# A change to a kernel

A Trainium2 kernel in raw Bass. Each change is traced through the code before it is run; then its result is given, and at the end why.

## The inputs

From the reference program:

~~~python
kernel_name = 'mk_prb_d1_jaxref_r8_fab4a4'
_drawn_inputs = setup_inputs
def setup_inputs(seed: int=0):
    np.random.seed(seed)
    _w = jnp.asarray
    def _L0_attn_setup():
        import jax, jax.numpy as jnp
        import numpy as np
        EPS = 1e-08
        GROUPS = 128
        def log_g(x):
            return jnp.where(x >= 0, jnp.log(jax.nn.relu(x) + 0.5 + EPS), -jax.nn.softplus(-x) + EPS)
        def grouped_linear(x, W):
            B, S, D = x.shape
            G = W.shape[0]
            xg = x.reshape(B, S, G, D // G)
            y = jnp.einsum('bsgi,goi->bsgo', xg, W)
            return y.reshape(B, S, -1)
        def parallel_scan_log(log_coeffs, log_values):
            a_star = jnp.cumsum(log_coeffs + EPS, axis=1)
            log_h0_plus_b_star = jax.lax.cumlogsumexp(log_values - a_star, axis=1)
            return jnp.exp(a_star + log_h0_plus_b_star)
        key = jax.random.key(seed)
        k_x, k_f, k_i, k_h = jax.random.split(key, 4)
        B, S, D, H = (4, 1024, 128, 128)
        din_g, dout_g = (D // GROUPS, H // GROUPS)
        fan_in = din_g
        bound = 1.0 / np.sqrt(fan_in)
        x_t = jax.random.normal(k_x, (B, S, D), dtype=jnp.float32)
        Wf = jax.random.uniform(k_f, (GROUPS, dout_g, din_g), jnp.float32, -bound, bound)
        Wi = jax.random.uniform(k_i, (GROUPS, dout_g, din_g), jnp.float32, -bound, bound)
        Wh = jax.random.uniform(k_h, (GROUPS, dout_g, din_g), jnp.float32, -bound, bound)
        return {'x_t': x_t, 'Wf': Wf, 'Wi': Wi, 'Wh': Wh}
    _L0_attn_in = _L0_attn_setup()
    def _L0_ffn_setup():
        import jax, jax.numpy as jnp
        import numpy as np
        TOP_K = 2
        key = jax.random.key(seed)
        ks = jax.random.split(key, 5)
        B, T, D, F, E = (4, 256, 128, 512, 8)
        s = 0.02
        return {'x': jax.random.normal(ks[0], (B, T, D), jnp.float32), 'gate_w': jax.random.normal(ks[1], (D, E), jnp.float32) * s, 'w1': jax.random.normal(ks[2], (E, D, F), jnp.float32) * s, 'w3': jax.random.normal(ks[3], (E, D, F), jnp.float32) * s, 'w2': jax.random.normal(ks[4], (E, F, D), jnp.float32) * s}
    _L0_ffn_in = _L0_ffn_setup()
    _d = {'L0_attn_x_t': _L0_attn_in['x_t'], 'L0_attn_Wf': _L0_attn_in['Wf'], 'L0_attn_Wi': _L0_attn_in['Wi'], 'L0_attn_Wh': _L0_attn_in['Wh'], 'L0_ffn_gate_w': _L0_ffn_in['gate_w'], 'L0_ffn_w1': _L0_ffn_in['w1'], 'L0_ffn_w3': _L0_ffn_in['w3'], 'L0_ffn_w2': _L0_ffn_in['w2']}
    _x0 = _d['L0_attn_x_t']
    _d['L0_attn_x_t'] = jax.random.normal(jax.random.fold_in(jax.random.key(seed), 1), (8, 256, 128), dtype=_x0.dtype)
    del _x0
    return _d
def setup_inputs(seed=0):
    import zlib
    import numpy as np
    out = dict(_drawn_inputs(seed))
    spreads = {}
    factors = {'L0_ffn_gate_w': 8.0,
     'L0_ffn_w1': 8.0,
     'L0_ffn_w3': 8.0,
     'L0_ffn_w2': 8.0,
     'L0_attn_Wf': 6.197,
     'L0_attn_Wi': 5.353}
    for name, (base, spread) in spreads.items():
        noise = np.random.default_rng([zlib.crc32(name.encode()), seed]).standard_normal(out[name].shape)
        drawn = base * np.exp(spread * noise) if base else spread * noise
        out[name] = jnp.asarray(drawn.astype(out[name].dtype))
    for name, factor in factors.items():
        out[name] = (out[name] * factor).astype(out[name].dtype)
    return out
~~~

## The kernel

This version passes the check below. Parts that the changes do not touch are left out, as marked.

~~~python
import math
from contextlib import ExitStack
import concourse.bass as bass
from concourse import mybir
ALU = mybir.AluOpType
ACT = mybir.ActivationFunctionType
AX = mybir.AxisListType
F32 = mybir.dt.float32
F16 = mybir.dt.float16
BF16 = mybir.dt.bfloat16
I32 = mybir.dt.int32
F32R = mybir.dt.float32r
P = 128
TOP_K = 2
LN_EPS = 1e-5
EPS = 1e-8
LOOP = 4
MASKED = -3.0e38
# ... lines 19 to 28 stand in the diff
    B, S, D = x.shape
    E, _, F = w1.shape
    T = B * S
    NT = T // P
    FC = F // P
    NSET = TOP_K * NT
    NB = T * TOP_K // P + E - 1
    assert D == P and T <= 2 ** 11 and 2 * LOOP < NB and S == 2 * P
    ROW = D + TOP_K
    GROUP = 8
# ... lines 39 to 44 stand in the diff
    y_rows = nc.dram_tensor("y_rows", [(TOP_K * NT + NB) * P, D], F32).ap()
    with ExitStack() as ctx:
        def sb(name, shape, dt=F32):
            return ctx.enter_context(nc.sbuf_tensor(name, shape, dt))
        def sem(name):
# ... lines 50 to 59 stand in the diff
        tiny = sb("tiny", [P, 1])
        quarter = sb("quarter", [P, 1])
        half = sb("half", [P, 1])
        ident = sb("ident", [P, P])
        before = sb("before", [P, P], BF16)
        ones = sb("ones", [P, P], BF16)
        expert_worth = sb("expert_worth", [P, E])
        rounder = sb("rounder", [P, E])
# ... lines 68 to 74 left out
        xs = sb("xs", [P, NT, D])
        xn = sb("xn", [P, NT, ROW])
        stats = sb("stats", [P, NT, 6])
        moments = sb("moments", [P, NT, 2])
# ... lines 79 to 81 left out
        rstd = sb("rstd", [P, NT])
        shift = sb("shift", [P, NT])
        masked = sb("masked", [P, NT, E])
        best_worth = sb("best_worth", [P, NT])
        is_choice = sb("is_choice", [P, TOP_K, NT, E], BF16)
        top_logit = sb("top_logit", [P, NT])
        gap = sb("gap", [P, NT])
        first_block = sb("first_block", [P, E + 1])
# ... lines 90 to 96 stand in the diff
        empty = sb("empty", [P, NB])
        dest_a = sb("dest_a", [P, NB])
        index = sb("index", [P, NB, 2], I32)
        passed = sb("passed", [1, NB, E])
        expert_f = sb("expert_f", [1, NB])
# ... lines 102 to 107 stand in the diff
            sb(f"{what}_seq", [P, S]) for what in ("turn1", "turn2", "relu2", "lift", "keep", "value", "h"))
        xg = sb("xg", [P, AHEAD, ROW])
# ... lines 110 to 121 stand in the diff
        hT_of = [hT_ps] * (NB - 1) + [gate_ps[NB % 2]]
        y_of = [y_ps] * (NB - 1) + [up_ps[NB % 2][:, 0:P]]
        logits_ps, earlier_ps, total_ps = (bank[n][:, 0:NT * E] for n in (4, 5, 6))
        inverse_ps = bank[7][:, 0:2 * NB]
        any1, second1 = inverse_ps[:, 0:NB], inverse_ps[:, NB:2 * NB]
        def spare(n, at, *shape):
            ap, dims = bank[n][:, at:at + math.prod(shape)], "abc"[:len(shape)]
# ... lines 129 to 140 stand in the diff
        block_no_ready = sem("block_no_ready")
        numbers_ready = sem("numbers_ready")
        consts_zero = sem("consts_zero")
        consts_ready = sem("consts_ready")
        wh_ready = sem("wh_ready")
        stats_ready = sem("stats_ready")
        moments_ready = sem("moments_ready")
# ... lines 148 to 154 stand in the diff
        xnT_by_act = sem("xnT_by_act")
        xnT_by_dve = sem("xnT_by_dve")
# ... lines 157 to 159 left out
        totals_ready = sem("totals_ready")
        earlier_ready = sem("earlier_ready")
# ... lines 162 to 167 stand in the diff
        slot_share_ready = sem("slot_share_ready")
# ... lines 169 to 171 left out
        index_step = sem("index_step")
# ... lines 173 to 181 stand in the diff
        sure_step = sem("sure_step")
# ... lines 183 to 188 left out
        h_ps_ready = sem("h_ps_ready")
# ... lines 190 to 195 stand in the diff
        up_done = sem("up_done")
# ... lines 197 to 203 left out
        y_back = [[sem(f"y_back{k}_{q}") for q in range(4)] for k in range(TOP_K)]
        first_added = sem("first_added")
        out_ready = sem("out_ready")
        out_stored = sem("out_stored")
# ... lines 208 to 228 stand in the diff
                          ).then_inc(y_back[k][q], 16)
# ... lines 230 to 232 left out
        def _(sp):
            def weights_in(m, g):
                experts = slice(2 * g, 2 * g + 2)
                if m == W2:
# ... lines 237 to 259 stand in the diff
            for q in range(4):
                y_load(sp, 0, q)
            for q in range(4):
                sp.wait_ge(out_ready, q + 1)
                sp.dma_start(out_rows[:, q * QT:(q + 1) * QT, :], base[:, q * QT:(q + 1) * QT, :]
                             ).then_inc(out_stored, 16)
            sp.wait_ge(out_stored, 64)
        @block.gpsimd
        def _(pool):
# ... lines 269 to 272 left out
            nc.gpsimd.memset(ident[:, :], 0.0).then_inc(consts_zero, 1)
# ... lines 274 to 279 stand in the diff
            nc.gpsimd.affine_select(out=before[:, :], in_=before[:, :], compare_op=ALU.is_gt, fill=0.0,
                                    base=0, pattern=[[1, P]], channel_multiplier=-1).then_inc(consts_ready, 1)
            nc.gpsimd.memset(keep_going[:, :, 0:1], 0.0).then_inc(consts_ready, 1)
            nc.gpsimd.memset(first_block[:, 0:1], 0.0).then_inc(consts_ready, 1)
            nc.gpsimd.memset(rounder[:, :], ROUND).then_inc(consts_ready, 1)
            nc.gpsimd.memset(tiny[:, :], TINY).then_inc(consts_ready, 1)
            nc.gpsimd.memset(quarter[:, :], 0.25).then_inc(consts_ready, 1)
            nc.gpsimd.memset(half[:, :], 0.5 * (1.0 + EPS)).then_inc(consts_ready, 1)
            for tile, pattern, start, per_partition in (
                    (expert_worth[:, :], [[-1, E]], E, 0), (token_no1[:, :], [[0, TOP_K], [1, NT]], 1, NT),
# ... lines 290 to 303 stand in the diff
                need(pool, slot_share_ready, b - AHEAD)
                nc.gpsimd.indirect_dma_start(
                    xg[:, j, :], None, xn_rows, bass.IndirectOffsetOnAxis(ap=index[:, b, 0:1], axis=0)
                ).then_inc(gathered[j], 16)
            def scatter(b):
                need(pool, yb_ready, b)
# ... lines 310 to 318 stand in the diff
                gather(b)
# ... lines 320 to 325 left out
            scatter(NB - 2)
# ... lines 327 to 384 stand in the diff
                nc.scalar.activation(relu2[:, :], xnT[:, seq], ACT.Relu, scale=twice_wh[:, :]).then_inc(cand_ready, 1)
            def update_gate(r):
                need(act, diff_ready, r)
                need(act, h_seq_ready, r - 1)
                nc.scalar.activation(turn1[:, :], f_part[:, bass.ds(r * S, S)], ACT.Tanh, scale=0.5
                                     ).then_inc(turn1_ready, 1)
                act.wait_ge(turn1_ready, r + 1)
                nc.scalar.activation(lift[:, :], turn1[:, :], ACT.Identity, bias=quarter[:, :], scale=0.25
                                     ).then_inc(update_ready, 1)
                nc.scalar.activation(keep_seq[:, :], turn1[:, :], ACT.Identity, bias=half[:, :],
                                     scale=-0.5 * (1.0 + EPS)).then_inc(update_ready, 1)
            def xg_high(c):
                need(act, xgT_ps_ready, c)
                need(act, up_done, c - 2)
                nc.scalar.activation(xg_hi[:, c % 2, :], xgT_ps, ACT.Copy).then_inc(xg_hi_ready, 1)
            def gate(c):
                need(act, gate_done, c)
                need(act, hb_ready, c - 2)
                nc.scalar.activation(silu[:, c % 2, :], gate_ps[c % 2][:, :], ACT.Silu).then_inc(silu_ready, 1)
            def turned_h(c):
                need(act, hT_ps_ready, c)
# ... lines 406 to 422 stand in the diff
            for b in range(NB - AHEAD, NB):
# ... lines 424 to 427 left out
        def _(dve):
            def stats_of(h):
                for t in range(h * HT, (h + 1) * HT):
                    if t % QT == 0:
                        dve.wait_ge(x_in[t // QT], 16)
                    nc.vector.bn_stats(stats[:, t, :], xs[:, t, :]).then_inc(stats_ready, 1)
            def moments_of(h):
                for t in range(h * HT, (h + 1) * HT):
                    dve.wait_ge(stats_ready, t + 1)
                    nc.vector.bn_aggr(moments[:, t, :], stats[:, t, :]).then_inc(moments_ready, 1)
                dve.wait_ge(moments_ready, (h + 1) * HT)
                nc.vector.tensor_scalar(var[:, h * HT:(h + 1) * HT], moments[:, h * HT:(h + 1) * HT, 1], LN_EPS,
                                        None, ALU.add).then_inc(var_ready, 1)
            def inverse_std():
                dve.wait_ge(root_ready, 2)
                nc.vector.reciprocal(rstd[:, :], root[:, :]).then_inc(rstd_step, 1)
                dve.wait_ge(rstd_step, 1)
                nc.vector.tensor_tensor(newton[:, :], rstd[:, :], rstd[:, :], ALU.mult).then_inc(rstd_step, 1)
                dve.wait_ge(rstd_step, 2)
                nc.vector.scalar_tensor_tensor(out=newton[:, :], in0=var[:, :], scalar=-0.5, in1=newton[:, :],
                                               op0=ALU.mult, op1=ALU.mult).then_inc(rstd_step, 1)
                dve.wait_ge(rstd_step, 3)
                nc.vector.scalar_tensor_tensor(out=rstd[:, :], in0=newton[:, :], scalar=1.5, in1=rstd[:, :],
                                               op0=ALU.add, op1=ALU.mult).then_inc(rstd_step, 1)
# ... lines 452 to 475 stand in the diff
            for k, logits, top in ((0, logits_ps.rearrange("p (t e) -> p t e", e=E), top_logit[:, :]),
                                   (1, masked[:, :, :], next_logit)):
                nc.vector.tensor_reduce(top, logits, AX.X, ALU.max).then_inc(routing_step, 1)
# ... lines 479 to 487 stand in the diff
                dve.wait_ge(routing_step, 5 * k + 3)
                nc.vector.tensor_reduce(best_worth[:, :], worth, AX.X, ALU.max).then_inc(routing_step, 1)
                dve.wait_ge(routing_step, 5 * k + 4)
                nc.vector.tensor_tensor(is_choice[:, k, :, :], worth, bcast(best_worth[:, :], [[1, NT], [0, E]]),
                                        ALU.is_equal).then_inc(choice_ready, 1)
                if k == 0:
                    dve.wait_ge(choice_ready, 1)
                    nc.vector.scalar_tensor_tensor(out=flat(masked[:, :, :]), in0=flat(is_choice[:, 0, :, :]),
# ... lines 496 to 501 stand in the diff
            nc.vector.tensor_copy(run_add[:, :, 1:NT], totals[:, :, 0:NT - 1]).then_inc(base_step, 1)
            dve.wait_ge(place_step, 1)
            nc.vector.tensor_scalar(count_up, count, (P - 1) / (2 * P), ROUND, ALU.add, ALU.add
                                    ).then_inc(place_step, 1)
            dve.wait_ge(base_step, 2)
            nc.vector.tensor_tensor_scan(tile_base[:, :, :].rearrange("p e t -> p (e t)"),
                                         keep_going[:, :, :].rearrange("p e t -> p (e t)"),
                                         run_add.rearrange("p e t -> p (e t)"), 0.0, ALU.mult,
                                         ALU.add).then_inc(base_step, 1)
            dve.wait_ge(place_step, 2)
            nc.vector.tensor_tensor_scan(first_block[:, 1:E + 1], count_up, rounder[:, :], 0.0, ALU.add,
                                         ALU.subtract).then_inc(place_step, 1)
# ... lines 514 to 541 left out
            nc.vector.tensor_tensor(in_block[:, :, :, :], in_block[:, :, :, :], bcast(token_no1[:, :], blocks_at),
                                    ALU.mult).then_inc(in_block_ready, 1)
            dve.wait_ge(slot_ready, 2)
            for n in range(NG):
                g = (n + NG // 2) % NG
                nc.vector.tensor_tensor(in_row[:, g, :, :], row_no[:, :, :],
                                        bcast(slot_row[:, :], [[0, P], [1, GROUP]], g * GROUP), ALU.is_equal
                                        ).then_inc(in_row_ready, 1)
            nc.vector.tensor_tensor(passed[:, :, :], bcast(block_no[0:1, :], [[1, NB], [0, E]]),
                                    bcast(first_block[0:1, 0:E], [[0, NB], [1, E]]), ALU.is_ge).then_inc(expert_step, 1)
            dve.wait_ge(expert_step, 1)
            nc.vector.tensor_reduce(expert_f[:, :], passed[:, :, :], AX.X, ALU.add).then_inc(expert_step, 1)
# ... lines 554 to 568 stand in the diff
                                           op0=ALU.is_equal, op1=ALU.mult).then_inc(index_step, 1)
# ... lines 570 to 574 left out
            def shares_from(c):
                j, count = c % AHEAD, min(LOOP, NB - c)
                for n in range(count):
                    landed(dve, gathered, c + n)
                need(dve, yb_ready, c + count - 1 - AHEAD)
                nc.vector.tensor_tensor(first_share[:, 0:count], xg[:, j:j + count, D], is_first[:, c:c + count],
                                        ALU.mult).then_inc(slot_share_step, 1)
# ... lines 582 to 589 stand in the diff
            def gated(c):
                need(dve, up_done, c)
                need(dve, silu_ready, c)
                need(dve, hT_ps_ready, c - 2)
                nc.vector.tensor_tensor(hb[:, c % 2, :], silu[:, c % 2, :], up_ps[c % 2][:, :], ALU.mult
                                        ).then_inc(hb_ready, 1)
            def result(c):
                need(dve, y_ps_ready, c)
                landed(dve, scattered, c - AHEAD)
                need(dve, slot_share_ready, c)
                nc.vector.tensor_scalar(yb[:, c % AHEAD, :], y_of[c], slot_share[:, c % AHEAD:c % AHEAD + 1], None,
                                        ALU.mult).then_inc(yb_ready, 1)
            def sure(r, n):
                dve.wait_ge(log_ready, 2)
                seq, part = bass.ds(r * S, S), (f_part, i_part)[n]
                nc.vector.scalar_tensor_tensor(out=part[:, seq], in0=xnT[:, seq], scalar=gru_cols[:, n:n + 1],
                                               in1=part[:, seq], op0=ALU.mult, op1=ALU.min).then_inc(sure_step, 1)
# ... lines 607 to 615 left out
            def scanned(r):
                dve.wait_ge(mix_ready, r + 1)
                dve.wait_ge(update_ready, 2 * r + 2)
                nc.vector.scalar_tensor_tensor(out=value_seq[:, :], in0=value_seq[:, :], scalar=1.0,
                                               in1=lift[:, :], op0=ALU.add, op1=ALU.mult).then_inc(value_ready, 1)
                dve.wait_ge(value_ready, r + 1)
                need(dve, h_ps_ready, r - 1)
                nc.vector.tensor_tensor_scan(h_seq[:, :], keep_seq[:, :], value_seq[:, :], 0.0, ALU.mult, ALU.add
                                             ).then_inc(h_seq_ready, 1)
            def added(r):
                dve.wait_ge(h_ps_ready, r + 1)
                tiles = bass.ds(r * (S // P), S // P)
# ... lines 628 to 640 stand in the diff
                if beside(c, 1) is not None:
# ... lines 642 to 644 left out
                if beside(c, 2) is not None:
# ... lines 646 to 653 stand in the diff
            result(NB - 1)
            dve.wait_ge(base_ready, B)
            for q in range(4):
                tiles = slice(q * QT, (q + 1) * QT)
                for k in range(TOP_K):
# ... lines 659 to 661 left out
                    nc.vector.tensor_tensor(base[:, tiles, :], base[:, tiles, :], y_back_at[k][:, tiles, :], ALU.add
                                            ).then_inc(out_ready if k == 1 else first_added, 1)
        @block.tensor
        def _(pe):
# ... lines 666 to 672 stand in the diff
                        for _ in range(WARM_LOOP):
# ... lines 674 to 706 stand in the diff
                pe.wait_ge(choice_ready, k + 1)
# ... lines 708 to 716 stand in the diff
                pe.wait_ge(in_row_ready, n + 1)
                for j in range(GROUP):
                    first, end = n == 0 and j == 0, n == NG - 1 and j == GROUP - 1
                    parts = 2 if g >= NG // 2 else 1
                    last = nc.tensor.matmul(inverse_ps[:, 0:parts * NB], in_row[:, g, :, j],
                                            bcast(in_block[:, g, :, :], [[0, parts], [GROUP, NB]], j),
                                            start=first, stop=end)
            last.then_inc(inverse_ready, 1)
            def weights_of(name, first, count):
                regs = [pe.alloc_register(f"{name}_at{n}") for n in range(count)]
                pe.reg_load(regs, expert_at[0:1, bass.ds(first, count)])
# ... lines 728 to 751 stand in the diff
                    need(pe, hT_ready, c - 1)
                for f in range(FC):
                    last = nc.tensor.transpose(hT_of[c][:, f * P:(f + 1) * P], hb[:, c % 2, f * P:(f + 1) * P],
                                               ident[:, :])
                last.then_inc(hT_ps_ready, 1)
            def down(c, at):
                j = c % 2
                if c == 0:
                    pe.wait_ge(w2_in, 16 * (E // 2))
# ... lines 761 to 763 left out
                for f in range(FC):
                    last = nc.tensor.matmul(y_of[c], hT[:, j, f * P:(f + 1) * P], w2_sb[:, bass.ds(at + f * D, D)],
                                            start=(f == 0), stop=(f == FC - 1))
                last.then_inc(y_ps_ready, 1)
            def turn_seq(r):
                pe.wait_ge(h_seq_ready, r + 1)
                for t in range(S // P):
                    last = nc.tensor.transpose(h_ps[:, t * P:(t + 1) * P], h_seq[:, t * P:(t + 1) * P], ident[:, :])
                last.then_inc(h_ps_ready, 1)
            def pe_block(c, weights_at):
                if c > 1:
                    turn_h(c - 2)
                if c > 2:
# ... lines 777 to 783 stand in the diff
            pe.wait_ge(expert_ready, 1)
            weights_at += weights_of("first", 0, LOOP + 2)
            stay_warm(WARM_BLOCKS, 6)
            pe.wait_ge(index_ready, 1)
            turn_x(0)
            for c in range(NB):
                if c >= LOOP and c % LOOP == 0 and len(weights_at) < NB:
                    at = len(weights_at)
# ... lines 792 to 818 left out
~~~

## The check

Each version is built for the chip and then run in the instruction-level simulator with its race detector on. The run must end, and the outputs must be finite and agree with the reference within bounds. A version can fail by a data race, a semaphore race, a deadlock, NaN or inf, wrong values, a read of memory that it has not written, or a refusal by the build. The simulator fills memory that was never written with NaN and refuses most reads of bytes that still belong to an earlier tile. The race detector takes semaphore waits and drains, with what follows from them, as order. Queue order serves between TensorE's matmuls and transposes, except in the row-tile case below; on another engine it does not order a compute instruction's write after an earlier compute instruction's read, whatever the distance. It also counts as data races, when nothing orders them, two engines on one PSUM bank and 32-partition quadrant, reads included; two matmuls from different row tiles of one tiling mode into one bank and quadrant; and two Pool instructions in which different Q7 cores both read or both write the same 16 partitions, the cores being counted from each operand's start partition. A wait on an engine's compute instruction covers its earlier compute instructions. Most reads of SBUF or PSUM bytes last written under another tensor's name are refused, padding included.

## Change 1, to the kernel above

~~~diff
--- before.py
+++ after.py
@@ -19,10 +19,9 @@
 ROUND = 1.5 * 2 ** 23
 TINY = 2.0 ** -60
 WARM_LOOP = 8
-WARM_START = 43
-WARM_CHOICE = (10, 8)
-WARM_INVERSE = 46
-WARM_BLOCKS = 8
+WARM_CHOICE = (10, 4)
+WARM_INVERSE = 24
+WARM_BLOCKS = 16
 def bcast(ap, pattern, offset=0):
     return bass.AP(ap.tensor, ap.offset + offset, [list(ap.ap[0])] + pattern)
 def mixed_layer(nc, x, Wf, Wi, Wh, gate_w, w1, w3, w2, out):
@@ -39,6 +38,7 @@
     NG = NSET // GROUP
     AHEAD = 16
     EARLY = 10
+    PLAIN = 8
     x_rows = x.rearrange("b (h p) d -> p (b h) d", p=P)
     out_rows = out.rearrange("b (h p) d -> p (b h) d", p=P)
     xn_rows = nc.dram_tensor("xn_rows", [T, ROW], F32).ap()
@@ -50,10 +50,12 @@
             return ctx.enter_context(nc.semaphore(name))
         W1, W3, W2 = 0, 1, 2
         HI, LO = 0, 1
+        w13_sb = sb("w13_sb", [P, 2 * E * F])
         split = sb("split", [P, 2, 2 * E * F], F32R)
-        raw = split[:, LO, :].bitcast(F32)
         w2_sb = sb("w2_sb", [P, E * F])
         gate_sb = sb("gate_sb", [P, E])
+        gate_mid = sb("gate_mid", [P, E])
+        means = sb("means", [P, P])
         gru_cols = sb("gru_cols", [P, 3])
         half_wh = sb("half_wh", [P, 1])
         twice_wh = sb("twice_wh", [P, 1])
@@ -90,7 +92,8 @@
         tile_base = sb("tile_base", [P, E, NT])
         slot_block = sb("slot_block", [P, NSET], F16)
         slot_row = sb("slot_row", [P, NSET], F16)
-        in_row = sb("in_row", [P, NG, P, GROUP], F16)
+        in_row = split[:, LO, 2 * E * F - NG * P * GROUP // 2:].bitcast(F16).rearrange(
+            "p (g r j) -> p g r j", g=NG, r=P)
         in_block = sb("in_block", [P, NG, NB, GROUP], F16)
         second = sb("second", [P, NB])
         is_first = sb("is_first", [P, NB])
@@ -102,6 +105,7 @@
         expert_at = sb("expert_at", [1, NB], I32)
         xnT = sb("xnT", [P, T])
         f_part = sb("f_part", [P, T])
+        xT = f_part
         i_part = sb("i_part", [P, T])
         base = xn[:, :, 0:D]
         turn1, turn2, relu2, lift, keep_seq, value_seq, h_seq = (
@@ -110,12 +114,13 @@
         first_share = sb("first_share", [P, LOOP])
         xg_hi = sb("xg_hi", [P, 2, P], F32R)
         xg_lo = sb("xg_lo", [P, 2, P], F32R)
+        xgT = sb("xgT", [P, 2, P])
         silu = sb("silu", [P, 2, F])
         hb = sb("hb", [P, 2, F])
         hT = sb("hT", [P, 2, F])
         slot_share = sb("slot_share", [P, AHEAD])
         yb = sb("yb", [P, AHEAD, D])
-        y_back_at = [raw[:, k * T:(k + 1) * T].rearrange("p (t d) -> p t d", d=D) for k in range(TOP_K)]
+        y_back_at = [w13_sb[:, k * T:(k + 1) * T].rearrange("p (t d) -> p t d", d=D) for k in range(TOP_K)]
         bank = [ctx.enter_context(nc.psum_tensor(f"bank{n}", [P, 512], F32)) for n in range(8)]
         gate_ps, up_ps, hT_ps = bank[0:2], bank[2:4], bank[4]
         xgT_ps, y_ps, h_ps = bank[5][:, 0:P], bank[6][:, 0:P], bank[7][:, 0:S]
@@ -129,12 +134,15 @@
             if len(shape) == 1:
                 return ap
             return ap.rearrange(f"p ({' '.join(dims)}) -> p {' '.join(dims)}", **dict(zip(dims, shape)))
-        hits, worth, next_logit = spare(0, 0, NT, E), spare(0, NT * E, NT, E), spare(0, 2 * NT * E, NT)
-        run_add, count, count_up = spare(1, 0, E, NT), spare(1, NT * E, E), spare(1, NT * E + E, E)
-        place_in, place_of = spare(2, 0, NT, E), spare(2, NT * E, NT, E)
-        picked, place = spare(3, 0, TOP_K, NT, E), spare(3, TOP_K * NT * E, NSET)
+        ONE = NT * E
+        gate_mean = spare(5, ONE, E)
+        hits, worth, next_logit = spare(4, ONE, NT, E), spare(4, 2 * ONE, NT, E), spare(4, 3 * ONE, NT)
+        run_add, count, count_up = spare(6, ONE, E, NT), spare(6, 2 * ONE, E), spare(6, 2 * ONE + E, E)
+        place_in, place_of = spare(5, 2 * ONE, NT, E), spare(5, 3 * ONE, NT, E)
+        picked, place = spare(7, 2 * ONE, TOP_K, NT, E), spare(6, 3 * ONE, NSET)
         x_in = [sem(f"x_in{q}") for q in range(4)]
         cols_in = sem("cols_in")
+        gate_in = sem("gate_in")
         raw_in = [[sem(f"raw_in{m}_{g}") for g in range(E // 2)] for m in range(2)]
         w2_in = sem("w2_in")
         row_up_ready = sem("row_up_ready")
@@ -148,7 +156,11 @@
         var_ready = sem("var_ready")
         root_ready = sem("root_ready")
         rstd_step = sem("rstd_step")
-        xn_by_dve = sem("xn_by_dve")
+        xT_ps_ready = sem("xT_ps_ready")
+        xT_ready = sem("xT_ready")
+        gate_mean_ready = sem("gate_mean_ready")
+        gate_mid_ready = sem("gate_mid_ready")
+        xn_by_pool = sem("xn_by_pool")
         xn_by_act = sem("xn_by_act")
         xn_stored = sem("xn_stored")
         xnT_ps_ready = sem("xnT_ps_ready")
@@ -162,6 +174,7 @@
         place_step = sem("place_step")
         base_step = sem("base_step")
         slot_ready = sem("slot_ready")
+        gap_step = sem("gap_step")
         gap_ready = sem("gap_ready")
         share_ready = sem("share_ready")
         slot_share_step = sem("slot_share_step")
@@ -173,9 +186,9 @@
         index_ready = sem("index_ready")
         expert_step = sem("expert_step")
         expert_ready = sem("expert_ready")
+        hi_by_dve = sem("hi_by_dve")
         hi_by_act = sem("hi_by_act")
-        lo_by_pool = sem("lo_by_pool")
-        lo_by_dve = sem("lo_by_dve")
+        lo_ready = sem("lo_ready")
         open_ready = sem("open_ready")
         log_ready = sem("log_ready")
         cand_ready = sem("cand_ready")
@@ -190,6 +203,7 @@
         base_ready = sem("base_ready")
         gathered = [sem(f"gathered{j}") for j in range(AHEAD)]
         xgT_ps_ready = sem("xgT_ps_ready")
+        xgT_ready = sem("xgT_ready")
         xg_hi_ready = sem("xg_hi_ready")
         xg_lo_ready = sem("xg_lo_ready")
         gate_done = sem("gate_done")
@@ -208,21 +222,26 @@
         block = ctx.enter_context(nc.Block())
         QT = NT // 4
         HT = NT // 2
-        NCONST = 12
+        NCONST = 13
         def need(eng, what, c):
             if c >= 0:
                 eng.wait_ge(what, c + 1)
         def landed(eng, what, c):
             if c >= 0:
                 eng.wait_ge(what[c % len(what)], 16 * (c // len(what) + 1))
-        FIRST = 3
+        FIRST = 5
         def beside(c, phase):
             at = c - FIRST - phase
             return at // LOOP if 0 <= at < B * LOOP and at % LOOP == 0 else None
         def piece(m, g):
             return slice((m * E + 2 * g) * F, (m * E + 2 * g + 2) * F)
         PIECES = [(m, g) for g in range(E // 2) for m in (W1, W3)]
-        LO_BY_POOL = 5
+        SOON = 2
+        def x_taken(eng, c):
+            if c < PLAIN:
+                need(eng, xgT_ready, c)
+            else:
+                need(eng, xg_lo_ready, c - PLAIN)
         def y_load(eng, k, q):
             rows = y_rows[k * T:(k + 1) * T, :].rearrange("(p t) d -> p t d", p=P)
             eng.dma_start(y_back_at[k][:, q * QT:(q + 1) * QT, :], rows[:, q * QT:(q + 1) * QT, :]
@@ -237,23 +256,17 @@
                     sp.dma_start(w2_sb[:, 2 * g * F:(2 * g + 2) * F].rearrange("p (e c d) -> p e c d", e=2, c=FC),
                                  w2[experts].rearrange("e (c p) d -> p e c d", p=P)).then_inc(w2_in, 16)
                 else:
-                    sp.dma_start(raw[:, piece(m, g)].rearrange("p (e f) -> p e f", e=2),
+                    sp.dma_start(w13_sb[:, piece(m, g)].rearrange("p (e f) -> p e f", e=2),
                                  (w1, w3)[m][experts].rearrange("e p f -> p e f")).then_inc(raw_in[m][g], 16)
             for q in range(4):
                 sp.dma_start(xs[:, q * QT:(q + 1) * QT, :], x_rows[:, q * QT:(q + 1) * QT, :]).then_inc(x_in[q], 16)
             weights_in(W1, 0)
             weights_in(W3, 0)
-            sp.dma_start(gate_sb[:, :], gate_w).then_inc(cols_in, 16)
             for n, src in enumerate((Wf, Wi, Wh)):
                 sp.dma_start(gru_cols[:, n:n + 1], src.rearrange("g o i -> g (o i)")).then_inc(cols_in, 16)
             for m, g in PIECES[2:]:
                 weights_in(m, g)
-            weights_in(W2, 0)
-            sp.wait_ge(xn_by_dve, 3)
-            sp.wait_ge(xn_by_act, 2)
-            sp.wait_ge(share_ready, 2)
-            sp.dma_start(xn_rows.rearrange("(p t) d -> p t d", p=P), xn[:, :, :]).then_inc(xn_stored, 16)
-            for g in (1, 2, 3):
+            for g in range(E // 2):
                 weights_in(W2, g)
             for b in range(NB - AHEAD, NB):
                 landed(sp, scattered, b)
@@ -274,6 +287,7 @@
             nc.gpsimd.memset(before[:, :], 1.0 / P).then_inc(consts_zero, 1)
             nc.gpsimd.memset(keep_going[:, :, :], 1.0).then_inc(consts_zero, 1)
             nc.gpsimd.memset(ones[:, :], 1.0 / P).then_inc(consts_ready, 1)
+            nc.gpsimd.memset(means[:, :], 1.0 / P).then_inc(consts_ready, 1)
             pool.wait_ge(consts_zero, 3)
             nc.gpsimd.affine_select(out=ident[:, :], in_=ident[:, :], compare_op=ALU.not_equal, fill=1.0,
                                     base=0, pattern=[[-1, P]], channel_multiplier=1).then_inc(consts_ready, 1)
@@ -290,14 +304,15 @@
                     (dump_row[:, :], [[P, NB]], TOP_K * T + 1, 1)):
                 nc.gpsimd.iota(tile, pattern, base=start, channel_multiplier=per_partition,
                                allow_small_or_imprecise_dtypes=True).then_inc(consts_ready, 1)
-            pool.wait_ge(cols_in, 64)
+            pool.wait_ge(rstd_step, 4)
+            for q in (2, 3):
+                for t in range(q * QT, (q + 1) * QT):
+                    last = nc.gpsimd.tensor_scalar(xn[:, t, 0:D], xs[:, t, :], moments[:, t, 0:1], rstd[:, t:t + 1],
+                                                   ALU.subtract, ALU.mult)
+                last.then_inc(xn_by_pool, 1)
+            pool.wait_ge(cols_in, 48)
             nc.gpsimd.tensor_scalar(half_wh[:, :], gru_cols[:, 2:3], 0.5, None, ALU.mult).then_inc(wh_ready, 1)
             nc.gpsimd.tensor_scalar(twice_wh[:, :], gru_cols[:, 2:3], 2.0, None, ALU.mult).then_inc(wh_ready, 1)
-            def low_part(n):
-                pool.wait_ge(hi_by_act, n + 1)
-                nc.gpsimd.tensor_tensor(split[:, LO, piece(*PIECES[n])], raw[:, piece(*PIECES[n])],
-                                        split[:, HI, piece(*PIECES[n])].bitcast(F32), ALU.subtract
-                                        ).then_inc(lo_by_pool, 1)
             def gather(b):
                 j = b % AHEAD
                 need(pool, xgT_ps_ready, b - AHEAD)
@@ -310,9 +325,6 @@
                 nc.gpsimd.indirect_dma_start(
                     y_rows, bass.IndirectOffsetOnAxis(ap=index[:, b, 1:2], axis=0), yb[:, b % AHEAD, :], None
                 ).then_inc(scattered[b % AHEAD], 16)
-            pool.wait_ge(xn_by_dve, 3)
-            for n in range(LO_BY_POOL):
-                low_part(n)
             pool.wait_ge(index_ready, 1)
             pool.wait_ge(xn_stored, 16)
             for b in range(EARLY):
@@ -327,58 +339,67 @@
             scatter(NB - 1)
         @block.scalar
         def _(act):
+            act.dma_start(gate_sb[:, :], gate_w).then_inc(gate_in, 16)
             nc.scalar.preload_act_table(ACT.Sqrt)
             def high_part(n):
                 m, g = PIECES[n]
                 act.wait_ge(raw_in[m][g], 16)
-                nc.scalar.activation(split[:, HI, piece(m, g)], raw[:, piece(m, g)], ACT.Copy).then_inc(hi_by_act, 1)
-            def turned(q):
-                act.wait_ge(xnT_ps_ready, q + 1)
-                nc.scalar.activation(xnT[:, q * QT * P:(q + 1) * QT * P], bank[q][:, :], ACT.Copy
-                                     ).then_inc(xnT_by_act, 1)
+                nc.scalar.activation(split[:, HI, piece(m, g)], w13_sb[:, piece(m, g)], ACT.Copy
+                                     ).then_inc(hi_by_act, 1)
+            def turned_raw(q):
+                act.wait_ge(xT_ps_ready, q + 1)
+                nc.scalar.activation(xT[:, q * QT * P:(q + 1) * QT * P], bank[q][:, :], ACT.Copy).then_inc(xT_ready, 1)
             def std_of(h):
                 act.wait_ge(var_ready, h + 1)
                 nc.scalar.activation(root[:, h * HT:(h + 1) * HT], var[:, h * HT:(h + 1) * HT], ACT.Sqrt
                                      ).then_inc(root_ready, 1)
-            def normalised(tiles):
-                for t in tiles:
+            def normalised(q):
+                for t in range(q * QT, (q + 1) * QT):
                     last = nc.scalar.activation(xn[:, t, 0:D], xs[:, t, :], ACT.Identity, bias=shift[:, t:t + 1],
                                                 scale=rstd[:, t:t + 1])
                 last.then_inc(xn_by_act, 1)
             act.wait_ge(row_up_ready, 1)
             nc.scalar.activation(row_no[:, :, :], bcast(row_up[:, :], [[1, P], [0, GROUP]]), ACT.Copy,
                                  scale=1.0 / (2 * P)).then_inc(numbers_ready, 1)
+            turned_raw(0)
+            turned_raw(1)
             act.wait_ge(block_no_ready, 1)
             nc.scalar.activation(block_no_of[:, :, :], bcast(block_no[:, :], [[1, NB], [0, GROUP]]), ACT.Copy
                                  ).then_inc(numbers_ready, 1)
             std_of(0)
+            turned_raw(2)
+            turned_raw(3)
             std_of(1)
-            high_part(0)
+            nc.scalar.preload_act_table_set("sigmoid_and_others")
             act.wait_ge(rstd_step, 5)
-            normalised(range(QT, 2 * QT))
-            turned(0)
-            turned(1)
-            normalised(range(4 * QT - 2, 4 * QT))
-            for n in range(1, len(PIECES)):
-                high_part(n)
-            nc.scalar.preload_act_table_set("sigmoid_and_others")
+            normalised(0)
+            normalised(1)
             act.wait_ge(gap_ready, 1)
             nc.scalar.activation(xn[:, :, D], gap[:, :], ACT.Sigmoid, scale=-1.0).then_inc(share_ready, 1)
             nc.scalar.activation(xn[:, :, D + 1], gap[:, :], ACT.Sigmoid).then_inc(share_ready, 1)
-            act.wait_ge(cols_in, 64)
-            act.wait_ge(xnT_by_act, 2)
-            act.wait_ge(xnT_by_dve, 2)
-            for n, part in enumerate((f_part, i_part)):
-                nc.scalar.activation(part[:, :], xnT[:, :], ACT.Sigmoid, scale=gru_cols[:, n:n + 1]
-                                     ).then_inc(open_ready, 1)
+            act.wait_ge(share_ready, 2)
+            act.wait_ge(xn_by_act, 2)
+            act.wait_ge(xn_by_pool, 2)
+            act.dma_start(xn_rows.rearrange("(p t) d -> p t d", p=P), xn[:, :, :]).then_inc(xn_stored, 16)
+            act.wait_ge(cols_in, 48)
+            for q in range(4):
+                act.wait_ge(xnT_ps_ready, q + 1)
+                for n, part in enumerate((f_part, i_part)):
+                    nc.scalar.activation(part[:, q * QT * P:(q + 1) * QT * P], bank[q][:, :], ACT.Sigmoid,
+                                         scale=gru_cols[:, n:n + 1]).then_inc(open_ready, 1)
             nc.scalar.preload_act_table_set("natural_log_exp_and_others")
             act.wait_ge(consts_ready, NCONST)
-            for n, part in enumerate((f_part, i_part)):
-                act.wait_ge(open_ready, n + 1)
+            act.wait_ge(open_ready, 8)
+            for part in (f_part, i_part):
                 nc.scalar.activation(part[:, :], part[:, :], ACT.Ln, bias=tiny[:, :]).then_inc(log_ready, 1)
             nc.scalar.preload_act_table_set("silu_and_others")
+            for q in (2, 3):
+                nc.scalar.activation(xnT[:, q * QT * P:(q + 1) * QT * P], bank[q][:, :], ACT.Copy
+                                     ).then_inc(xnT_by_act, 1)
             def candidate(r):
                 act.wait_ge(wh_ready, 2)
+                act.wait_ge(xnT_by_act, 2)
+                act.wait_ge(xnT_by_dve, 2)
                 need(act, mix_ready, r - 1)
                 seq = bass.ds(r * S, S)
                 nc.scalar.activation(turn2[:, :], xnT[:, seq], ACT.Tanh, scale=half_wh[:, :]).then_inc(cand_ready, 1)
@@ -406,17 +427,17 @@
                 need(act, y_ps_ready, c - 2)
                 nc.scalar.activation(hT[:, c % 2, :], hT_of[c][:, :], ACT.Copy).then_inc(hT_ready, 1)
             def act_block(c):
-                if 0 < c < NB - 1:
+                if PLAIN <= c + 1 < NB:
                     xg_high(c + 1)
                 gate(c)
                 if c > 0:
                     turned_h(c - 1)
+                if c + SOON < len(PIECES):
+                    high_part(c + SOON)
                 if beside(c, 0) is not None:
                     candidate(beside(c, 0))
                 if beside(c, 2) is not None:
                     update_gate(beside(c, 2))
-            xg_high(0)
-            xg_high(1)
             for c in range(NB):
                 act_block(c)
             turned_h(NB - 1)
@@ -452,24 +473,16 @@
                 dve.wait_ge(rstd_step, 4)
                 nc.vector.scalar_tensor_tensor(out=shift[:, :], in0=moments[:, :, 0], scalar=-1.0, in1=rstd[:, :],
                                                op0=ALU.mult, op1=ALU.mult).then_inc(rstd_step, 1)
-            def normalised(tiles):
-                for t in tiles:
-                    last = nc.vector.tensor_scalar(xn[:, t, 0:D], xs[:, t, :], moments[:, t, 0:1],
-                                                   rstd[:, t:t + 1], ALU.subtract, ALU.mult)
-                last.then_inc(xn_by_dve, 1)
             def turned(q):
-                dve.wait_ge(xnT_ps_ready, q + 1)
                 nc.vector.tensor_copy(xnT[:, q * QT * P:(q + 1) * QT * P], bank[q][:, :]).then_inc(xnT_by_dve, 1)
-            for h in range(2):
-                stats_of(h)
-                moments_of(h)
+            stats_of(0)
+            moments_of(0)
+            dve.wait_ge(gate_in, 16)
+            dve.wait_ge(gate_mean_ready, 1)
+            nc.vector.tensor_tensor(gate_mid[:, :], gate_sb[:, :], gate_mean, ALU.subtract).then_inc(gate_mid_ready, 1)
+            stats_of(1)
+            moments_of(1)
             inverse_std()
-            normalised(range(0, QT))
-            normalised(range(2 * QT, 3 * QT))
-            normalised(range(3 * QT, 4 * QT - 2))
-            turned(2)
-            turned(3)
-            dve.wait_ge(xnT_by_act, 2)
             nc.vector.memset(run_add[:, :, 0:1], (1 - P) / (2 * P)).then_inc(base_step, 1)
             dve.wait_ge(consts_ready, NCONST)
             dve.wait_ge(logits_ready, 1)
@@ -479,9 +492,6 @@
                 dve.wait_ge(routing_step, 5 * k + 1)
                 nc.vector.tensor_tensor(hits, logits, bcast(top, [[1, NT], [0, E]]), ALU.is_equal
                                         ).then_inc(routing_step, 1)
-                if k == 1:
-                    nc.vector.tensor_tensor(gap[:, :], next_logit, top_logit[:, :], ALU.subtract
-                                            ).then_inc(gap_ready, 1)
                 dve.wait_ge(routing_step, 5 * k + 2)
                 nc.vector.tensor_tensor(worth, hits, bcast(expert_worth[:, :], [[0, NT], [1, E]]), ALU.mult
                                         ).then_inc(routing_step, 1)
@@ -496,6 +506,9 @@
                                                    scalar=MASKED, in1=logits_ps, op0=ALU.mult,
                                                    op1=ALU.add).then_inc(routing_step, 1)
                     dve.wait_ge(routing_step, 5)
+            nc.vector.tensor_tensor(gap[:, :], next_logit, top_logit[:, :], ALU.subtract).then_inc(gap_step, 1)
+            dve.wait_ge(gap_step, 1)
+            nc.vector.tensor_tensor(gap[:, :], gap[:, :], rstd[:, :], ALU.mult).then_inc(gap_ready, 1)
             totals = total_ps.rearrange("p (t e) -> p e t", e=E)
             dve.wait_ge(totals_ready, 1)
             nc.vector.tensor_reduce(count, totals, AX.X, ALU.add).then_inc(place_step, 1)
@@ -554,15 +567,23 @@
             dve.wait_ge(expert_step, 2)
             nc.vector.tensor_scalar(expert_at[:, :], expert_f[:, :], float(F), -float(F), ALU.mult, ALU.add
                                     ).then_inc(expert_ready, 1)
+            def high_part(n):
+                m, g = PIECES[n]
+                dve.wait_ge(raw_in[m][g], 16)
+                nc.vector.tensor_copy(split[:, HI, piece(m, g)], w13_sb[:, piece(m, g)]).then_inc(hi_by_dve, 1)
             def low_part(n):
-                dve.wait_ge(hi_by_act, n + 1)
-                nc.vector.tensor_tensor(split[:, LO, piece(*PIECES[n])], raw[:, piece(*PIECES[n])],
+                if n < SOON:
+                    dve.wait_ge(hi_by_dve, n + 1)
+                else:
+                    dve.wait_ge(hi_by_act, n - SOON + 1)
+                nc.vector.tensor_tensor(split[:, LO, piece(*PIECES[n])], w13_sb[:, piece(*PIECES[n])],
                                         split[:, HI, piece(*PIECES[n])].bitcast(F32), ALU.subtract
-                                        ).then_inc(lo_by_dve, 1)
+                                        ).then_inc(lo_ready, 1)
             dve.wait_ge(inverse_ready, 1)
             nc.vector.tensor_scalar(index[:, :, 0], any1, -1.0, 0.0, ALU.add, ALU.max).then_inc(index_ready, 1)
-            for n in range(LO_BY_POOL, len(PIECES)):
-                low_part(n)
+            dve.wait_ge(open_ready, 8)
+            turned(0)
+            turned(1)
             nc.vector.tensor_scalar(is_first[:, :], second1, 0.0, None, ALU.is_equal).then_inc(index_step, 1)
             nc.vector.tensor_scalar(second[:, :], second1, 0.0, float(T), ALU.is_gt, ALU.mult).then_inc(index_step, 1)
             nc.vector.scalar_tensor_tensor(out=empty[:, :], in0=any1, scalar=0.0, in1=dump_row[:, :],
@@ -582,8 +603,12 @@
                 dve.wait_ge(slot_share_step, c // LOOP + 1)
                 nc.vector.tensor_tensor(slot_share[:, j:j + count], first_share[:, 0:count],
                                         xg[:, j:j + count, D + 1], ALU.max).then_inc(slot_share_ready, count)
+            def turned_x(c):
+                need(dve, xgT_ps_ready, c)
+                need(dve, up_done, c - 2)
+                nc.vector.tensor_copy(xgT[:, c % 2, :], xgT_ps).then_inc(xgT_ready, 1)
             def xg_low(c):
-                need(dve, xg_hi_ready, c)
+                need(dve, xg_hi_ready, c - PLAIN)
                 need(dve, up_done, c - 2)
                 nc.vector.tensor_tensor(xg_lo[:, c % 2, :], xgT_ps, xg_hi[:, c % 2, :].bitcast(F32), ALU.subtract
                                         ).then_inc(xg_lo_ready, 1)
@@ -628,13 +653,17 @@
                 nc.vector.tensor_tensor(base[:, tiles, :], h_ps.rearrange("p (t d) -> p t d", d=D), xs[:, tiles, :],
                                         ALU.add).then_inc(base_ready, 1)
             def dve_block(c):
-                if 0 < c < NB - 1:
+                if 0 < c < PLAIN - 1:
+                    turned_x(c + 1)
+                elif PLAIN <= c + 1 < NB:
                     xg_low(c + 1)
                 gated(c)
                 if c % LOOP == 1:
                     shares_from(c - 1)
                 if c > 1:
                     result(c - 2)
+                if 0 < c <= len(PIECES) - SOON:
+                    low_part(c + SOON - 1)
                 if beside(c, 0) is not None:
                     sure(beside(c, 0), 0)
                     sure(beside(c, 0), 1)
@@ -646,8 +675,12 @@
                     mixed(beside(c, 2))
                 if beside(c, 3) is not None:
                     scanned(beside(c, 3))
-            xg_low(0)
-            xg_low(1)
+            turned_x(0)
+            high_part(0)
+            low_part(0)
+            turned_x(1)
+            high_part(1)
+            low_part(1)
             for c in range(NB):
                 dve_block(c)
             result(NB - 2)
@@ -666,7 +699,7 @@
             pe.wait_ge(consts_ready, NCONST)
             def stay_warm(count, idle_bank=7):
                 def idle_product():
-                    nc.tensor.matmul(bank[idle_bank][:, 2 * P:], ones[:, :], ident[:, :].bitcast(BF16), start=True,
+                    nc.tensor.matmul(bank[idle_bank][:, 0:2 * P], ones[:, :], ident[:, :].bitcast(BF16), start=True,
                                      stop=True)
                 if count >= WARM_LOOP:
                     with pe.Fori(0, count // WARM_LOOP):
@@ -674,33 +707,35 @@
                             idle_product()
                 for _ in range(count % WARM_LOOP):
                     idle_product()
+            def turn_raw(q):
+                pe.wait_ge(x_in[q], 16)
+                for t in range(q * QT, (q + 1) * QT):
+                    last = nc.tensor.transpose(bank[q][:, (t % QT) * P:(t % QT + 1) * P], xs[:, t, :], ident[:, :])
+                last.then_inc(xT_ps_ready, 1)
             def logits_of(q):
+                pe.wait_ge(xT_ready, q + 1)
                 for t in range(q * QT, (q + 1) * QT):
-                    last = nc.tensor.matmul(logits_ps[:, t * E:(t + 1) * E], xnT[:, t * P:(t + 1) * P], gate_sb[:, :],
+                    last = nc.tensor.matmul(logits_ps[:, t * E:(t + 1) * E], xT[:, t * P:(t + 1) * P], gate_mid[:, :],
                                             start=True, stop=True)
                 return last
             def turn_xn(q):
+                if q < 2:
+                    pe.wait_ge(xn_by_act, q + 1)
+                else:
+                    pe.wait_ge(xn_by_pool, q - 1)
                 for t in range(q * QT, (q + 1) * QT):
                     last = nc.tensor.transpose(bank[q][:, (t % QT) * P:(t % QT + 1) * P], xn[:, t, 0:D], ident[:, :])
                 last.then_inc(xnT_ps_ready, 1)
-            stay_warm(WARM_START)
-            pe.wait_ge(xn_by_dve, 1)
-            turn_xn(0)
-            pe.wait_ge(xn_by_act, 1)
-            turn_xn(1)
-            pe.wait_ge(xn_by_dve, 2)
-            turn_xn(2)
-            pe.wait_ge(cols_in, 64)
-            pe.wait_ge(xnT_by_act, 1)
+            turn_raw(0)
+            pe.wait_ge(gate_in, 16)
+            nc.tensor.matmul(gate_mean, means[:, :], gate_sb[:, :], start=True, stop=True).then_inc(gate_mean_ready, 1)
+            turn_raw(1)
+            pe.wait_ge(gate_mid_ready, 1)
             logits_of(0)
-            pe.wait_ge(xnT_by_act, 2)
             logits_of(1)
-            pe.wait_ge(xnT_by_dve, 1)
+            turn_raw(2)
             logits_of(2)
-            pe.wait_ge(xn_by_dve, 3)
-            pe.wait_ge(xn_by_act, 2)
-            turn_xn(3)
-            pe.wait_ge(xnT_by_dve, 2)
+            turn_raw(3)
             logits_of(3).then_inc(logits_ready, 1)
             for k in range(TOP_K):
                 stay_warm(WARM_CHOICE[k])
@@ -708,9 +743,13 @@
                 picks = flat(is_choice[:, k, :, :])
                 total = nc.tensor.matmul(total_ps, ones[:, :], picks, start=(k == 0), stop=(k == TOP_K - 1))
                 earlier = nc.tensor.matmul(earlier_ps, before[:, :], picks, start=(k == 0), stop=(k == TOP_K - 1))
+                if k == 0:
+                    turn_xn(0)
             total.then_inc(totals_ready, 1)
             earlier.then_inc(earlier_ready, 1)
-            stay_warm(WARM_INVERSE)
+            for q in (1, 2, 3):
+                turn_xn(q)
+            stay_warm(WARM_INVERSE, 4)
             pe.wait_ge(in_block_ready, 2)
             for n in range(NG):
                 g = (n + NG // 2) % NG
@@ -728,24 +767,31 @@
                 return [pe.snap(reg, donate=True, min_val=0, max_val=(E - 1) * F) for reg in regs]
             def weights(part, at, width):
                 return split[:, part, bass.ds(at, width)]
+            def plain_product(out_ps, j, at):
+                return nc.tensor.matmul(out_ps, xgT[:, j, :], w13_sb[:, bass.ds(at, F)], start=True, stop=True)
             def product(out_ps, j, at):
                 nc.tensor.matmul(out_ps, xg_hi[:, j, :], weights(HI, at, F), start=True, stop=False)
                 nc.tensor.matmul(out_ps, xg_hi[:, j, :], weights(LO, at, F), start=False, stop=False)
                 return nc.tensor.matmul(out_ps, xg_lo[:, j, :], weights(HI, at, F), start=False, stop=True)
             def turn_x(c):
                 landed(pe, gathered, c)
-                need(pe, xg_lo_ready, c - 1)
+                x_taken(pe, c - 1)
                 nc.tensor.transpose(xgT_ps, xg[:, c % AHEAD, 0:D], ident[:, :]).then_inc(xgT_ps_ready, 1)
             def up(c, at):
                 j = c % 2
                 if c == 0:
-                    pe.wait_ge(lo_by_pool, LO_BY_POOL)
-                    pe.wait_ge(lo_by_dve, len(PIECES) - LO_BY_POOL)
-                need(pe, xg_lo_ready, c)
+                    for m, g in PIECES:
+                        pe.wait_ge(raw_in[m][g], 16)
+                if c == PLAIN:
+                    pe.wait_ge(lo_ready, len(PIECES))
+                x_taken(pe, c)
                 need(pe, silu_ready, c - 2)
                 need(pe, hb_ready, c - 2)
-                product(gate_ps[j][:, :], j, at + W1 * E * F).then_inc(gate_done, 1)
-                product(up_ps[j][:, :], j, at + W3 * E * F).then_inc(up_done, 1)
+                multiply = plain_product if c < PLAIN else product
+                multiply(gate_ps[j][:, :], j, at + W1 * E * F).then_inc(gate_done, 1)
+                if c == 0:
+                    turn_x(1)
+                multiply(up_ps[j][:, :], j, at + W3 * E * F).then_inc(up_done, 1)
             def turn_h(c):
                 need(pe, hb_ready, c)
                 if c < NB - 1:
@@ -777,7 +823,7 @@
                     down(c - 3, weights_at[c - 3])
                 if beside(c, 5) is not None:
                     turn_seq(beside(c, 5))
-                if c < NB - 1:
+                if 0 < c < NB - 1:
                     turn_x(c + 1)
                 up(c, weights_at[c])
             weights_at = []
~~~

### Trace

1. Hunks in order.
   - Constants: WARM_START goes, WARM_CHOICE (10, 4), WARM_INVERSE 24, WARM_BLOCKS 16. PLAIN = 8 is new.
   - Buffers: new `w13_sb`, `gate_mid`, `means`, `xgT`. `in_row` becomes a view of `split[:, LO, ...]`, `xT` a second name for `f_part`, and `y_back_at` a view of `w13_sb`.
   - PSUM scratch moves: `hits`, `worth`, `next_logit` to bank 4; `run_add`, `count`, `count_up`, `place` to bank 6; `gate_mean`, `place_in`, `place_of` to bank 5; `picked` to bank 7.
   - Semaphores for raw transposes, gate mean, Pool normalisation, `gap_step`, `hi_by_dve`, `lo_ready`, `xgT_ready`. NCONST is 13, FIRST 5.
   - SP: the gate load and the `xn_rows` store go to the ACT queue. Pool normalises quarters 2 and 3.
   - ACT: raw copies, sigmoid straight from banks 0-3, high parts spread over blocks 0-5. DVE: gate centring, two-step gap, `turned_x`, high parts 0 and 1, spread low parts.
   - PE: raw transposes, logits from `xT`, `turn_xn(0)` moved after the first choice and `(1)` to `(3)` after the second, `stay_warm(WARM_INVERSE, 4)`, plain products for eight blocks.

2. Sizes: T = 8*256 = 2048, NT = 16, E = 8, NSET = 32, NG = 4, NB = 32 + 7 = 39, ONE = 128. Bank 4 holds logits 0:128, `hits` 128:256, `worth` 256:384, `next_logit` 384:400. Bank 6 holds total 0:128, `run_add` 128:256, `count` 256:264, `count_up` 264:272, `place` 384:416. Bank 5 holds earlier 0:128, `gate_mean` 128:136, `place_in` 256:384, `place_of` 384:512. Bank 7 holds inverse 0:78 and `picked` 256:512. Everything fits within 512 columns.

3. NCONST: the one constant added on Pool is `means`, with `consts_ready` incremented. 12 + 1 = 13 agrees.

4. Does the start-up chain deadlock? PE runs `turn_raw(0)`, the mean matmul, `turn_raw(1)`, then waits for `gate_mid_ready`. DVE reaches `gate_mid` after only `stats_of(0)`, `moments_of(0)`, `gate_in` and `gate_mean_ready`. ACT runs `turned_raw(0)`, `(1)`, `std_of(0)`, `turned_raw(2)`, `(3)`, `std_of(1)`; the second pair needs `turn_raw(2)` and `(3)`, which need only earlier copies. `inverse_std` waits for `root_ready` 2 afterwards. No cycle appears.

5. Does `xT` over `f_part` lose data? The sigmoids write `f_part` quarter q after `xnT_ps_ready` q+1. All `logits_of` matmuls precede those transposes on PE, and a wait on an engine's compute instruction covers its earlier compute instructions. The tensor name is the same. `turn_xn(0)` overwrites bank 0 after PE has waited on `xT_ready`, which covers the ACT copy out of it. Closed.

6. Are the centred logits correct without normalisation? Subtracting the gate's column mean removes each token's mean, and the positive `rstd` does not change the ranking. The gap is rescaled by `nc.vector.tensor_tensor(gap[:, :], gap[:, :], rstd[:, :], ALU.mult)`, behind `gap_step`. The values hold.

7. Bank 4 while the choices run. With k = 0, DVE reads `logits_ps` after `logits_ready`, writes `hits` and `worth`, and signals `choice_ready` 1. PE then writes banks 6, 5 and 0. Between choices DVE works in bank 4 and SBUF, and PE's warm products use bank 7. These do not meet.

8. Bank 4 after the second choice. In DVE order: `is_choice[:, 1]` increments `choice_ready` to 2. Then comes `nc.vector.tensor_tensor(gap[:, :], next_logit, top_logit[:, :], ALU.subtract).then_inc(gap_step, 1)`, reading bank 4 columns 384:400 on all four quadrants. This read comes after the increment that PE waits on.

9. PE's side: `pe.wait_ge(choice_ready, k + 1)` with k = 1, total, earlier, then `turn_xn(1)` to `(3)`, then `stay_warm(WARM_INVERSE, 4)`. Its 24 products, a loop of three trips of eight, write `bank[4][:, 0:2P]` on all 128 partitions. Which wait could stand after the gap read? `turn_xn(1)` waits for `xn_by_act` 2; ACT signals it in `normalised(1)`, before its own `act.wait_ge(gap_ready, 1)`. `turn_xn(2)` and `(3)` wait for `xn_by_pool` 1 and 2, which hang on `rstd_step` 4. `pe.wait_ge(in_block_ready, 2)`, which would come late enough, stands after `stay_warm`. No PE wait covers the gap read.

10. Do disjoint columns save it? The products write 0:256 and the read takes 384:400, but both lie in the same 2 KiB bank and quadrants. The Trainium skill's PSUM page says that TensorE writing and VectorE reading one bank and quadrant collide even at disjoint columns. Nor is there the reverse order: nothing makes the gap read wait for the warm products. The pair is unordered both ways. The old code had `next_logit` in bank 0 and warmed bank 7, so this meeting is new.

11. Bank 6 warm-up: `stay_warm(WARM_BLOCKS, 6)` follows `expert_ready`, a late DVE signal covering the printed scans in that bank. Bank 7 warm products before the choices precede PE's inverse matmuls, and DVE's printed reads of that bank come behind `inverse_ready` or `h_ps_ready`, later PE increments.

12. `in_row` over LO: its view is the last 2048 words of 8192, overlapping the W3 pieces of g = 2 and 3. The first low part follows `dve.wait_ge(inverse_ready, 1)`, which covers PE's reads. Closed.

13. The PLAIN boundary: DVE makes `xgT` 0 and 1 first, then 2 to 7 in blocks 1 to 6; block 7 makes `xg_low(8)` with `xg_hi_ready` 1 from ACT block 7. `x_taken(8)` waits for `xg_lo_ready` 1. High parts 2 to 7 come from ACT blocks 0 to 5 and low parts 2 to 7 from DVE blocks 1 to 6, so `lo_ready` reaches 8 before `up(8)`. Counts agree.

14. Weighing: the one fault found is the bank-4 pair, the gap read against the inverse warm-up products, unordered by semaphores whatever the timing. It falls before any output exists. The forecast is a data race reported on PSUM bank 4.

Verdict before the run: it fails with a data race (chance of passing: 5 in 100).

### Result

The version failed with a data race.

~~~text
PsumBankConflict: PSUM bank conflict (core 0): PE WRITE(bank4) and the earlier DVE READ(bank4) both use PSUM bank 4, partitions 0-31, and nothing orders them: the earlier instruction is DVE instruction #53 and engine PE is only synchronized with DVE instructions through #52.
Prior Instruction I-1059 : DVE TensorTensor out=[dt.float32@gap_set:[[16, 128], [1, 16]]] in=[dt.float32@bank4_set+384:[[512, 128], [1, 16]], dt.float32@top_logit_set:[[16, 128], [1, 16]]] op=AluOpType.subtract  update:S[gap_step]++1
Current Instruction I-1862 :  PE Matmult out=[dt.float32@bank4_set:[[512, 128], [1, 256]]] in=[dt.bfloat16@ident_set:[[256, 128], [1, 256]], dt.bfloat16@ones_set:[[128, 128], [1, 128]]] start_tensor_calc=True stop_tensor_calc=True tile_size=(128, 128) tile_position=(0, 0) 
~~~

## Trying a fix

Steps 8 to 10 found it: DVE #53 is the `gap_step` subtraction reading bank 4 at 384, and PE's `choice_ready` wait reaches #52. PE must wait for `gap_step`. Likewise, `up(0)` and `up(1)` overwrite banks 2 and 3 without waiting for ACT's `xnT_by_act` copies.

~~~diff
--- before.py
+++ after.py
@@ -750,4 +750,5 @@
             for q in (1, 2, 3):
                 turn_xn(q)
+            pe.wait_ge(gap_step, 1)
             stay_warm(WARM_INVERSE, 4)
             pe.wait_ge(in_block_ready, 2)
@@ -781,4 +782,5 @@
                 j = c % 2
                 if c == 0:
+                    pe.wait_ge(xnT_by_act, 2)
                     for m, g in PIECES:
                         pe.wait_ge(raw_in[m][g], 16)
~~~

`gap_step` 1 puts the last printed bank-4 read before the warm products. `xnT_by_act` 2 puts both ACT copies before the first products in banks 2 and 3. Neither producer waits for later PE work, so no cycle appears, and both counts are reached once. No buffer or semaphore is added. The remaining risk lies in the left-out lines and in some other moved scratch or buffer whose fault the first error hid. Chance of passing: 83 in 100.

The patched version passed the check.

The patched version passed; it was not run on a chip. The wait for `gap_step` cures the bank-4 race and keeps the warm-up. No run tested the second hunk alone; the printed code shows that pair unordered without it. `xnT_by_act` 2 also holds the bank-0 gate product, `turn_x(1)` and the bank-2 product, which needs only count 1, so some overlap with ACT is given up.

## Why change 1 failed

The message and the Trainium skill's PSUM page give the same rule: two engines in one bank and quadrant need an order, even at disjoint columns. Before the change the gap read and the warm products used banks 0 and 7, and the read stood before `is_choice[:, 1]`, so PE's wait for `choice_ready` 2 ahead of the inverse warm-up covered it as well. On a chip an overlap raises `PSUM_COLLISION` and can spoil the read, hence the shares. The read is issued soon and PE has twelve transposes first, so an overlap may be rare; not run.

The trace in hindsight. The trace's forecast was right, and steps 8 to 10 decided it.

One reason in step 4 is too narrow: `turn_raw(2)` and `(3)` do not "need only earlier copies". In PE order they also stand behind `pe.wait_ge(gate_mid_ready, 1)` and their own `x_in` waits. `gate_mid` needs nothing from ACT except the gate load, which ACT issues before its first wait, so there is still no cycle. Recounted: 24 products are three trips of eight, `next_logit` is 384:400, `xn_by_act` reaches 2 before `gap_ready` is waited for, and `in_row` takes the last 2048 of 8192 words.

One question the trace did not ask: what orders ACT's `xnT` copies out of banks 2 and 3 before `up(0)` and `up(1)` write `up_ps`. No printed wait in the failing version does. DVE's wait for `open_ready` 8 covers ACT's sigmoids, but the copies come after them. The failing run stopped at the bank-4 pair, and the patched version already had the wait, so no run showed this second race. Step 11 rests partly on printed lines only, as it says.

To carry over. When PSUM scratch or idle warm-up products move to another bank, list every other engine's access to that bank and quadrant, whatever the columns, and for each access find the wait, in one direction or the other, that orders it against the moved one. An increment on an earlier instruction does not cover a read issued after it.
